# A change to a kernel

A Trainium2 kernel in raw Bass. Each change is traced through the code before it is run; then its result is given, and at the end why.

## The inputs

From the reference program:

~~~python
kernel_name = 'mk_lm_tower_d2_tok_ids256_r4_8c5da0'
~~~

The reference program's inputs, by name, type and shape:

~~~text
x: int32 [32, 512]
L0_tok_turns: float32 [50257, 4]
L0_tok_poly_coeffs: float32 [4, 5, 64]
L0_attn_Q: float32 [8, 64, 64]
L0_attn_E: float32 [8, 64, 64]
L0_ffn_gamma: float32 [64]
L0_ffn_beta: float32 [64]
L0_ffn_Wr: float32 [64, 8]
L0_ffn_br: float32 [8]
L0_ffn_W1: float32 [8, 64, 128]
L0_ffn_b1: float32 [8, 128]
L0_ffn_W2: float32 [8, 128, 64]
L0_ffn_b2: float32 [8, 64]
L1_attn_wq: float32 [1024, 64]
L1_attn_wkv: float32 [128, 64]
L1_attn_wo: float32 [64, 1024]
L1_attn_q_norm_w: float32 [64]
L1_attn_k_norm_w: float32 [64]
L1_ffn_attention_mask: float32 [8, 1, 1, 1024]
L1_ffn_wr: float32 [64, 1]
L1_ffn_br: float32 [1]
L1_ffn_w1: float32 [64, 256]
L1_ffn_b1: float32 [256]
L1_ffn_w2: float32 [256, 64]
L1_ffn_b2: float32 [64]
~~~

## The kernel

This version passes the check below. Parts that the changes do not touch are left out, as marked.

~~~python
from contextlib import ExitStack
import numpy as np
import concourse.bass as bass
# ... lines 4 to 9 stand in the diff
ACT = mybir.ActivationFunctionType
AX = mybir.AxisListType.X
P = 128
B, S, D = 32, 512, 64
NT = S // P
TURNS, DEG = 4, 5
# ... lines 16 to 18 left out
NE, HID = 8, 128
NQ = 16
NP = NQ // 2
FF = 256
FC = FF // P
KEEP = 255
EPS = 1e-5
RMS_EPS = 1.1920929e-07
NEG = -1e30
TAKEN = -3.0e38
QK = NQ + 1
VC = D + 1
BANK = 512
def wait(eng, sem, value):
    if isinstance(value, int) and value <= 0:
        return
    eng.wait_ge(sem, value)
def apart(eng, passed):
    eng.sem_inc(passed, 1)
def each(ap, n):
    return ap.unsqueeze(2).broadcast_to([ap.shape[0], ap.shape[1], n])
def flat(ap):
    return ap.rearrange("p a b -> p (a b)")
# ... lines 42 to 44 left out
def layernorm_dve(eng, b, src, cent, sq, st, dst, step, var_ready, rstd_ready, ready):
    base = LN_STEPS * b
    eng.tensor_reduce(st[:, 0, :], src, AX, ALU.add).then_inc(step, 1)
    eng.wait_ge(step, base + 1)
    eng.tensor_scalar(st[:, 1, :], st[:, 0, :], 1.0 / D, None, ALU.mult).then_inc(step, 1)
    eng.wait_ge(step, base + 2)
    eng.tensor_tensor(cent, src, each(st[:, 1, :], D), ALU.subtract).then_inc(step, 1)
    eng.wait_ge(step, base + 3)
    eng.tensor_tensor(sq, cent, cent, ALU.mult).then_inc(step, 1)
    eng.wait_ge(step, base + 4)
    eng.tensor_reduce(st[:, 2, :], sq, AX, ALU.add).then_inc(var_ready, 1)
    eng.wait_ge(rstd_ready, b + 1)
    for d in dst:
        last = eng.tensor_tensor(d, cent, each(st[:, 3, :], D), ALU.mult)
    last.then_inc(ready, 1)
def rstd_pool(eng, n, out, ssum, tmp, mhalf, width, eps, sum_ready, tmp_ready, ready, passed):
    eng.wait_ge(sum_ready, n + 1)
    apart(eng, passed)
    eng.tensor_scalar(tmp, ssum, 1.0 / width, eps, ALU.mult, ALU.add).then_inc(tmp_ready, 1)
    eng.wait_ge(tmp_ready, n + 1)
    eng.tensor_tensor(out, tmp, mhalf, ALU.pow).then_inc(ready, 1)
def batches(eng, body, first=0, last=B):
# ... lines 67 to 69 left out
def embed_attend_experts(nc, w, ids, turns, hid, psum):
    with ExitStack() as ctx:
        def sb(name, shape, dt=F32):
            return ctx.enter_context(nc.sbuf_tensor(name, shape, dt))
        def sem(name):
            return ctx.enter_context(nc.semaphore(name))
        def bank(n, lo, hi, parts=P):
# ... lines 77 to 161 left out
        passed_pool, passed_pe, passed_dve = (sem(f"s1_passed_{e}") for e in ("pool", "pe", "dve"))
# ... lines 163 to 188 left out
                pool.tensor_tensor(r, t, w["mhalf"][:, 0:NT], ALU.pow).then_inc(s_zvt, 1)
# ... lines 190 to 197 left out
                pool.tensor_tensor(t, t, w["mhalf"][:, 0:NT], ALU.pow).then_inc(s_zvt, 1)
# ... lines 199 to 211 left out
        def _(pe):
            def mm(out, lhsT, rhs, start=True, stop=True):
                return pe.matmul(out, lhsT, rhs, start=start, stop=stop)
# ... lines 215 to 226 left out
            def project(b):
                pe.wait_ge(s_r, b + 1)
                for j in range(NT):
                    last = pe.transpose(bank(0, j * P, j * P + P), r2[:, j, :, :].rearrange("p a b -> p (a b)"),
                                        w["ident"][:, :])
                last.then_inc(s_rT, 1)
                pe.wait_ge(s_rTs, b + 1)
                for p in range(HP0):
                    if p == 1:
                        wait(pe, s_Oms, NT * b)
                    if p >= 2:
                        pe.wait_ge(s_As, HP0 * b + p - 1)
                    mm(bank(1 + p % 2, 0, S), w["qw0"][:, p * P:(p + 1) * P], rT[0:D, :]).then_inc(s_A, 1)
            def attend(b, j):
# ... lines 241 to 270 left out
                dst = bank(0, 5 * D, 6 * D)
# ... lines 272 to 338 left out
        def _(act):
# ... lines 340 to 342 left out
            def project(b):
                act.wait_ge(s_rT, b + 1)
                act.copy(rT[:, :], bank(0, 0, S)).then_inc(s_rTs, 1)
                for p in range(HP0):
                    act.wait_ge(s_A, HP0 * b + p + 1)
                    act.copy(AT[:, p, :], bank(1 + p % 2, 0, S)).then_inc(s_As, 1)
# ... lines 349 to 357 left out
            def expert_input(b):
                act.wait_ge(s_zT, b + 1)
                wait(act, s_hT, NE * b)
                act.activation(xnT[:, :], bank(4, 0, S, D), ACT.Identity, bias=w["bet"][:, 0:1],
                               scale=w["gam"][:, 0:1]).then_inc(s_xn, 1)
# ... lines 363 to 399 left out
        def _(dve):
            def powers(b):
# ... lines 402 to 414 left out
                dve.tensor_scalar(tk[:, 4, :], gath[:, :], 0.0, 2.0, ALU.is_ge, ALU.mult).then_inc(s_tk, 1)
                dve.wait_ge(s_tk, base + 6)
                dve.scalar_tensor_tensor(xv[:, :, 1], tk[:, 4, :], -1.0, tk[:, 3, :], ALU.add, ALU.mult).then_inc(s_tk, 1)
                dve.wait_ge(s_tk, base + 7)
                dve.tensor_tensor(xv[:, :, 2], xv[:, :, 1], xv[:, :, 1], ALU.mult).then_inc(s_tk, 1)
                dve.wait_ge(s_tk, base + 8)
                dve.tensor_tensor(xv[:, :, 3], xv[:, :, 1], xv[:, :, 2], ALU.mult).then_inc(s_tk, 1)
                dve.tensor_tensor(xv[:, :, 4], xv[:, :, 2], xv[:, :, 2], ALU.mult).then_inc(s_xp, 1)
            def attend_input(b):
                dve.wait_ge(s_h0, b + 1)
                dve.tensor_copy(flat(h0[:, :, :]), bank(1, 0, NT * D)).then_inc(s_h0s, 1)
# ... lines 426 to 429 left out
            def attend(b, j):
# ... lines 431 to 433 left out
                dve.tensor_tensor(Om[:, j % 2, :, :], psum[:, 2 * BANK:4 * BANK].rearrange("p (h t) -> p h t", t=P),
                                  w["causal"][:, :].unsqueeze(1).broadcast_to([P, H0, P]), ALU.mult).then_inc(s_Oms, 1)
                if j >= 1:
# ... lines 437 to 439 left out
                    else:
                        dve.wait_ge(s_GE, 3 * b + j - 1)
                        dve.tensor_tensor(Gs[:, :], Gs[:, :], bank(0, 0, D, D), ALU.add).then_inc(s_Gs, 1)
            def residual(b, j):
                dve.wait_ge(s_att, NT * b + j + 1)
                dve.tensor_tensor(h1[:, j, :], h0[:, j, :], bank(0, 5 * D, 6 * D), ALU.add).then_inc(s_h1, 1)
# ... lines 446 to 450 left out
            def gate(b):
                base = GATE_STEPS * b
                dve.wait_ge(s_lg, b + 1)
                dve.tensor_tensor(lg[:, :, :], bank(4, 0, NT * NE).rearrange("p (a e) -> p a e", e=NE),
                                  w["br0"][:, :].unsqueeze(1).broadcast_to([P, NT, NE]), ALU.add).then_inc(s_gate, 1)
# ... lines 456 to 463 left out
                dve.tensor_tensor(gd[:, 0, :], top[:, :, 0], top[:, :, 1], ALU.subtract).then_inc(s_gd, 1)
# ... lines 465 to 472 left out
                dve.tensor_scalar(gd[:, 3, :], gd[:, 1, :], -0.5, 0.5, ALU.mult, ALU.add).then_inc(s_gate, 1)
                dve.wait_ge(s_gate, base + 3 + 2 * NT)
                for k in range(2):
                    dve.tensor_tensor(gw[:, 2 + k, :, :], gw[:, k, :, :], each(gd[:, 2 + k, :], NE),
                                      ALU.mult).then_inc(s_gate, 1)
                dve.wait_ge(s_gate, base + 5 + 2 * NT)
                wait(dve, s_wT, b)
                dve.tensor_tensor(wfull[:, :, :], gw[:, 2, :, :], gw[:, 3, :, :], ALU.add).then_inc(s_w, 1)
            def start_sum(b):
                dve.wait_ge(s_b2, b + 1)
                dve.tensor_tensor(flat(acc[:, :, :]), flat(h1[:, :, :]), bank(4, 2 * P, 2 * P + NT * D),
                                  ALU.add).then_inc(s_acc0, 1)
            def add_expert(b, e):
                dve.wait_ge(s_y, NE * b + e + 1)
                dve.tensor_tensor(ytmp[:, e % 2, :, :], bank(7, 0, NT * D).rearrange("p (a d) -> p a d", d=D),
                                  each(wfull[:, :, e], D), ALU.mult).then_inc(s_yt, 1)
                dve.wait_ge(s_yt, NE * b + e + 1)
                if e == 0:
                    dve.wait_ge(s_acc0, b + 1)
                else:
                    dve.wait_ge(s_acc, NE * b + e)
                dst = acc[:, :, :] if e < NE - 1 else row(hid, b)
                dve.tensor_tensor(dst, acc[:, :, :], ytmp[:, e % 2, :, :], ALU.add).then_inc(s_acc, 1)
# ... lines 496 to 501 left out
            def both(b):
# ... lines 503 to 507 left out
                for j in range(NT):
                    attend(b, j)
                    add_expert(b - 1, 2 * j)
                    residual(b, j)
# ... lines 512 to 517 left out
            start_sum(B - 1)
            for e in range(NE):
                add_expert(B - 1, e)
def windowed_attention(nc, w, hid, psum):
    with ExitStack() as ctx:
        def sb(name, shape, dt=F32):
# ... lines 524 to 555 stand in the diff
        s_sq = sem("s2_sq")
        s_ssum = sem("s2_ssum")
        s_sst = sem("s2_sst")
        s_rms = sem("s2_rms")
# ... lines 560 to 568 stand in the diff
        s_e = sem("s2_e")
        s_p = sem("s2_p")
        s_pv = sem("s2_pv")
        s_rcp = sem("s2_rcp")
        s_o = sem("s2_o")
        s_oT = sem("s2_oT")
# ... lines 575 to 699 stand in the diff
                pe.wait_ge(s_p, n + 1)
                wait(pe, s_o, n)
# ... lines 702 to 757 stand in the diff
                wait(act, s_ssum, n)
                wait(act, s_pv, NP * (n - 2))
                act.activation(sq[:, :, :], qk_ps, ACT.Square)
                act.copy(vv[:, j, 0:D], v_ps).then_inc(s_sq, 1)
# ... lines 762 to 778 stand in the diff
                    if c == 0:
# ... lines 780 to 880 stand in the diff
            return ctx.enter_context(nc.sbuf_tensor(name, shape, dt))
        def sem(name):
            return ctx.enter_context(nc.semaphore(name))
        def bank(n, lo, hi, parts=P):
            return psum[0:parts, n * BANK + lo:n * BANK + hi]
        lnc = sb("lnc3", [P, NT, D])
# ... lines 887 to 889 left out
        xT = sb("xT3", [D, S])
        gf = sb("gf", [P, FC, S])
        wcol = sb("wcol", [P, NT])
        yb = sb("yb", [P, NT, D])
        wrow = sb("wrow", [1, S])
# ... lines 895 to 898 left out
        s_x = sem("s3_x")
        s_base = sem("s3_base")
        s_xT = sem("s3_xT")
        s_xTs = sem("s3_xTs")
# ... lines 903 to 912 left out
        passed_pool, passed_pe, passed_dve = (sem(f"s3_passed_{e}") for e in ("pool", "pe", "dve"))
# ... lines 914 to 928 left out
        def _(pe):
            def transpose_x(b):
                pe.wait_ge(s_x, b + 1)
                wait(pe, s_xTs, b)
                apart(pe, passed_pe)
                for j in range(NT):
                    last = pe.transpose(bank(0, j * P, j * P + P, D), x3[:, j, :], w["ident"][:, :])
                last.then_inc(s_xT, 1)
            def feed(b):
                pe.wait_ge(s_xTs, b + 1)
# ... lines 939 to 942 left out
                pe.matmul(bank(7, 0, S, 1), w["wrf"][:, :], xT[:, :], start=True, stop=True).then_inc(s_w, 1)
                for c in range(FC):
                    wait(pe, s_g, FC * b)
                    pe.matmul(bank(1 + c, 0, S), w["w1f"][:, c * P:(c + 1) * P], xT[:, :], start=True,
                              stop=True).then_inc(s_h, 1)
            def out(b):
                pe.wait_ge(s_g, FC * b + FC)
# ... lines 950 to 966 left out
        def _(act):
            def copy_xT(b):
                act.wait_ge(s_xT, b + 1)
                wait(act, s_h, FC * b)
                act.copy(xT[:, :], bank(0, 0, S, D)).then_inc(s_xTs, 1)
            def feed(b):
                act.wait_ge(s_w, b + 1)
                wait(act, s_wall, 16 * b)
                act.activation(wrow[:, :], bank(7, 0, S, 1), ACT.Identity,
                               bias=w["brf"][0:1, 0:1]).then_inc(s_wrow, 1)
                for c in range(FC):
                    act.wait_ge(s_h, FC * b + c + 1)
                    wait(act, s_y, b)
                    act.activation(gf[:, c, :], bank(1 + c, 0, S), ACT.Gelu_apprx_tanh,
                                   bias=w["b1f"][:, c:c + 1]).then_inc(s_g, 1)
# ... lines 982 to 990 left out
        def _(dve):
            def norm(b):
                wait(dve, s_xT, b)
                layernorm_dve(dve, b, row(hid, b), lnc[:, :, :], lnq[:, :, :], lns, [x3[:, :, :]],
                              s_ln, s_var, s_rstd, s_x)
                dve.wait_ge(s_x, b + 1)
                dve.tensor_tensor(row(hid, b), row(hid, b), x3[:, :, :], ALU.add).then_inc(s_base, 1)
            def out(b):
                dve.wait_ge(s_w, b + 1)
                wait(dve, s_zw, b)
                dve.tensor_scalar(wcol[:, :], bank(6, 0, NT), w["brf"][:, 0:1], None, ALU.add).then_inc(s_wcol, 1)
                dve.wait_ge(s_y, b + 1)
                dve.tensor_tensor(yb[:, :, :], bank(5, 0, NT * D).rearrange("p (a d) -> p a d", d=D),
                                  w["b2f"][:, :].unsqueeze(1).broadcast_to([P, NT, D]), ALU.add).then_inc(s_yb, 1)
                dve.wait_ge(s_yb, b + 1)
                dve.tensor_tensor(row(zw, b), yb[:, :, :], each(wcol[:, :], D), ALU.mult).then_inc(s_zw, 1)
# ... lines 1007 to 1014 left out
def select_and_store(nc, w, hid, zw, wall, psum, out):
    OG = 4
    ROUNDS = (KEEP + 1) // 8
    with ExitStack() as ctx:
        def sb(name, shape, dt=F32):
            return ctx.enter_context(nc.sbuf_tensor(name, shape, dt))
        def sem(name):
            return ctx.enter_context(nc.semaphore(name))
# ... lines 1023 to 1029 left out
        add = sb("add", [P, 2, OG, NT, D])
# ... lines 1031 to 1040 left out
        passed_pool, passed_pe, passed_dve = (sem(f"s4_passed_{e}") for e in ("pool", "pe", "dve"))
        block = ctx.enter_context(nc.Block())
        @block.vector
        def _(dve):
# ... lines 1045 to 1065 left out
            dve.scalar_tensor_tensor(sel[:, :], work[:, :], TAKEN, drop[:, :], ALU.is_equal,
                                     ALU.subtract).then_inc(s_sel, 1)
            dve.wait_ge(s_selT, 1)
            dve.tensor_copy(selT[:, :, :].rearrange("p a b -> p (a b)"), psum[:, 0:NT * B]).then_inc(s_selTs, 1)
            dve.wait_ge(s_selTs, 1)
            for q in range(B // OG):
# ... lines 1072 to 1075 left out
                dve.tensor_tensor(add[:, q % 2, :, :, :], zw[:, rows, :, :], m, ALU.mult).then_inc(s_add, 1)
                dve.wait_ge(s_add, q + 1)
                dve.tensor_tensor(hid[:, rows, :, :], hid[:, rows, :, :], add[:, q % 2, :, :, :],
                                  ALU.add).then_inc(s_out, 1)
        @block.tensor
        def _(pe):
            pe.wait_ge(s_sel, 1)
            for j in range(NT):
                last = pe.transpose(psum[:, j * B:(j + 1) * B], sel[:, j * P:(j + 1) * P], w["ident"][0:B, 0:B])
# ... lines 1085 to 1088 left out
                sp.wait_ge(s_out, q + 1)
                sp.dma_start(out_v[:, q * OG:(q + 1) * OG, :, :].rearrange("p b j d -> p (b j) d"),
                             hid[:, q * OG:(q + 1) * OG, :, :].rearrange("p b j d -> p (b j) d")).then_inc(s_done, 16)
            sp.wait_ge(s_done, 16 * (B // OG))
SHAPES = {
    "ident": (P, [P]), "causal": (P, [P]), "wmask_f": (P, [2 * P]), "cos_t": (P, [NT, D]), "sin_t": (P, [NT, D // 2]),
# ... lines 1095 to 1102 stand in the diff
    with ExitStack() as ctx:
        def sb(name, shape, dt=F32):
            return ctx.enter_context(nc.sbuf_tensor(name, shape, dt))
        def sem(name):
            return ctx.enter_context(nc.semaphore(name))
        w = {}
        for name, (parts, free) in SHAPES.items():
            w[name] = sb("c_" + name, [parts] + free)
# ... lines 1111 to 1123 stand in the diff
                for name in SHAPES:
                    parts, free = SHAPES[name]
                    dst = w[name]
                    dst = dst[:, :] if len(free) == 1 else dst[:, :, :]
                    sp.dma_start(dst, a[name]).then_inc(s_load, 16)
            @block.vector
            def _(dve):
                dve.wait_ge(s_load, 16 * len(SHAPES))
# ... lines 1132 to 1138 stand in the diff
        select_and_store(nc, w, hid, zw, wall, psum, out)
def layouts(x):
    f = {k: np.asarray(v) for k, v in x.items()}
    t = np.arange(S, dtype=np.float32)[:, None]
    freq = np.float32(10000.0) ** (-2.0 * np.arange(D // 2, dtype=np.float32) / D)
    theta = (t * freq[None, :].astype(np.float32)).astype(np.float32)
    cos = np.cos(theta).astype(np.float32).reshape(NT, P, D // 2).transpose(1, 0, 2)
    sin = np.sin(theta).astype(np.float32).reshape(NT, P, D // 2).transpose(1, 0, 2)
    q, k = np.arange(P)[:, None], np.arange(2 * P)[None, :] - P
    b2p = np.zeros((NT, NE, NT, D), np.float32)
    for j in range(NT):
        b2p[j, :, j, :] = f["L0_ffn_b2"]
    arrays = {
        "ident": np.eye(P, dtype=np.float32),
        "causal": np.triu(np.ones((P, P), np.float32)),
        "wmask_f": np.where((k <= q) & (q - k <= P), 0.0, NEG).astype(np.float32),
        "cos_t": np.repeat(cos, 2, axis=2), "sin_t": sin, "nsin_t": -sin,
        "iota8": np.tile(np.arange(NE, dtype=np.float32), (P, 1)),
        "iota_row": np.tile(np.arange(S, dtype=np.float32), (B, 1)),
        "mhalf": np.full((P, QK), -0.5, np.float32),
        "coef": f["L0_tok_poly_coeffs"].reshape(NF, D),
        "qw0": f["L0_attn_Q"].transpose(1, 0, 2).reshape(D, H0 * D),
        "ew0": f["L0_attn_E"].transpose(2, 0, 1).reshape(D, H0 * D),
        "gam": f["L0_ffn_gamma"].reshape(D, 1), "bet": f["L0_ffn_beta"].reshape(D, 1),
# ... lines 1163 to 1172 stand in the diff
    }
    arrays = {k: np.ascontiguousarray(v) for k, v in arrays.items()}
    ids = np.ascontiguousarray(f["x"].reshape(B * NT, P).T)
    return arrays, ids, np.ascontiguousarray(f["L0_tok_turns"])
def kernel(**inputs):
    import concourse.bacc as bacc
# ... lines 1179 to 1188 left out
    out = nc.dram_tensor("out", (B, S, D), F32, kind="ExternalOutput").ap()
# ... lines 1190 to 1192 left out
~~~

## The check

Each version is built for the chip and then run in the instruction-level simulator with its race detector on. The run must end, and the outputs must be finite and agree with the reference within bounds. A version can fail by a data race, a semaphore race, a deadlock, NaN or inf, wrong values, a read of memory that it has not written, or a refusal by the build. The simulator fills memory that was never written with NaN and refuses most reads of bytes that still belong to an earlier tile.

## Change 1, to the kernel above

~~~diff
--- before.py
+++ after.py
@@ -4,6 +4,7 @@
 from concourse import mybir
 F32 = mybir.dt.float32
 BF16 = mybir.dt.bfloat16
+F16 = mybir.dt.float16
 I32 = mybir.dt.int32
 U32 = mybir.dt.uint32
 ALU = mybir.AluOpType
@@ -524,32 +525,35 @@
             return ctx.enter_context(nc.sbuf_tensor(name, shape, dt))
         def sem(name):
             return ctx.enter_context(nc.semaphore(name))
+        NPROB = 4
         lnc = sb("lnc2", [P, NT, D])
         lnq = sb("lnq2", [P, NT, D])
         lns = sb("lns2", [P, 5, NT])
         x2 = sb("x2", [P, NT, D])
-        xT = sb("xT", [D, S])
+        xs = sb("xs", [P, NT, 2, D], F16)
+        xsT = sb("xsT", [P, S], F16)
         sq = sb("sq", [P, QK, D])
         ss = sb("ss", [P, 3, QK])
         ra = sb("ra", [P, QK, D])
         rb = sb("rb", [P, QK, D])
         rc = sb("rc", [P, QK, D])
-        qn = sb("qn", [P, QK + 1, D])
-        qT = sb("qT", [P, 2, NP, P])
-        qTb = sb("qTb", [P, 2, NP, P], BF16)
-        kT = sb("kT", [P, S])
-        kTb = sb("kTb", [P, S], BF16)
+        qn = sb("qn", [P, QK, D])
+        qs = sb("qs", [P, NQ + 2, 2, D], F16)
+        qT = sb("qT", [P, 2, NQ * P], F16)
+        kT = sb("kT", [P, 2, S], F16)
         vv = sb("vv", [P, NT, VC])
         mb = sb("mb", [P, 2, NQ], BF16)
-        prob = sb("prob", [P, 2, 2, 2, P])
+        prob = sb("prob", [P, NPROB, 2, 2, P])
         rcp = sb("rcp", [P, 2, 2])
-        o = sb("o", [P, NQ, D])
+        o = sb("o", [P, 2, NQ, D])
         oT = sb("oT", [P, NP, P])
         s_ln = sem("s2_ln")
         s_var = sem("s2_var")
         s_vt = sem("s2_vt")
         s_rstd = sem("s2_rstd")
         s_x = sem("s2_x")
+        s_xh = sem("s2_xh")
+        s_xl = sem("s2_xl")
         s_xT = sem("s2_xT")
         s_xTs = sem("s2_xTs")
         s_qkv = sem("s2_qkv")
@@ -560,9 +564,10 @@
         s_rab = sem("s2_rab")
         s_rot = sem("s2_rot")
         s_qn = sem("s2_qn")
+        s_qh = sem("s2_qh")
+        s_qs = sem("s2_qs")
         s_qkT = sem("s2_qkT")
         s_qTs = sem("s2_qTs")
-        s_qTb = sem("s2_qTb")
         s_S1 = sem("s2_S1")
         s_m = sem("s2_m")
         s_ST = sem("s2_ST")
@@ -575,125 +580,128 @@
         s_oTs = sem("s2_oTs")
         s_y = sem("s2_y")
         s_h = sem("s2_h")
+        passed_pool, passed_pe = (sem(f"s2_passed_{e}") for e in ("pool", "pe"))
         proj = psum[:, 0:3 * BANK]
         qk_ps = proj[:, 0:QK * D].rearrange("p (h d) -> p h d", d=D)
         v_ps = proj[:, QK * D:(QK + 1) * D]
-        kT_ps = proj[:, 1152:1152 + P]
+        qT_ps = psum[:, 0:2 * BANK].bitcast(F16)
+        kT_ps = psum[:, 2 * BANK:2 * BANK + P].bitcast(F16)
         y_ps = proj[:, 1280:1280 + D]
         def blocks(j):
             return 2 if j > 0 else 1
-        def pair(bank):
-            return psum[:, bank * BANK:(bank + 2) * BANK].rearrange("p (h c) -> p h c", h=2)
-        def probs(j, i):
-            return prob[:, i % 2, :, :, :]
-        def tiles(eng, step, final):
-            def batch(b, last):
-                for j in range(NT):
-                    if j + 1 < NT:
-                        step(b, j, b, j + 1)
-                    elif not last:
-                        step(b, j, b + 1, 0)
-                    else:
-                        final(b, j)
-            batch(0, False)
+        def after(b, j, n):
+            if isinstance(b, int) and NT * b + j + n >= NT * B:
+                return None
+            return (b + (j + n) // NT, (j + n) % NT)
+        def tiles(eng, step):
+            for j in range(NT):
+                step(0, j)
             with eng.Fori(1, B - 1, 1) as b:
-                batch(b, False)
-            batch(B - 1, True)
-        passed_pool, passed_pe, passed_dve = (sem(f"s2_passed_{e}") for e in ("pool", "pe", "dve"))
+                for j in range(NT):
+                    step(b, j)
+            for j in range(NT):
+                step(B - 1, j)
         block = ctx.enter_context(nc.Block())
         @block.gpsimd
         def _(pool):
             def norm(b):
                 rstd_pool(pool, b, lns[:, 3, :], lns[:, 2, :], lns[:, 4, :], w["mhalf"][:, 0:NT], D, EPS,
                           s_var, s_vt, s_rstd, passed_pool)
-            def rotate(b, j):
+            def add_rotation(b, j):
                 n = NT * b + j
-                rstd_pool(pool, n, ss[:, 2, :], ss[:, 0, :], ss[:, 1, :], w["mhalf"][:, :], D, RMS_EPS,
+                pool.wait_ge(s_rab, n + 1)
+                wait(pool, s_qn, n)
+                pool.tensor_tensor(rc[:, :, :], ra[:, :, :], rb[:, :, :], ALU.add).then_inc(s_rot, 1)
+            def rms(b, j):
+                rstd_pool(pool, NT * b + j, ss[:, 2, :], ss[:, 0, :], ss[:, 1, :], w["mhalf"][:, :], D, RMS_EPS,
                           s_ssum, s_sst, s_rms, passed_pool)
-                pool.wait_ge(s_rab, n + 1)
-                pool.tensor_tensor(rc[:, :, :], ra[:, :, :], rb[:, :, :], ALU.add).then_inc(s_rot, 1)
-            def round_qk(b, j):
-                n = NT * b + j
-                pool.wait_ge(s_qTs, n + 1)
-                wait(pool, s_m, NP * (n - 1))
+            def window(b, j, i):
+                pool.wait_ge(s_e, NP * (NT * b + j) + i + 1)
                 apart(pool, passed_pool)
-                pool.tensor_copy(kTb[:, j * P:(j + 1) * P], kT[:, j * P:(j + 1) * P])
-                pool.tensor_copy(qTb[:, j % 2, :, :], qT[:, j % 2, :, :]).then_inc(s_qTb, 1)
-            def window(b, j, i):
-                n = NP * (NT * b + j) + i
-                pool.wait_ge(s_e, n + 1)
-                apart(pool, passed_pool)
-                p = probs(j, i)
+                p = prob[:, i % NPROB, :, :, :]
                 last = pool.affine_select(out=p[:, :, 0, :], in_=p[:, :, 0, :], compare_op=ALU.is_ge, fill=0.0, base=0,
                                           pattern=[[0, 2], [1, P]], channel_multiplier=-1)
                 if blocks(j) == 2:
                     last = pool.affine_select(out=p[:, :, 1, :], in_=p[:, :, 1, :], compare_op=ALU.is_ge, fill=0.0,
                                               base=0, pattern=[[0, 2], [-1, P]], channel_multiplier=1)
                 last.then_inc(s_p, 1)
-            def step(b, j, nb, nj):
-                if nj == 0:
-                    norm(nb)
-                for i in range(3):
+            def step(b, j):
+                nxt, ahead = after(b, j, 1), after(b, j, 2)
+                for i in range(NP):
                     window(b, j, i)
-                rotate(nb, nj)
-                for i in range(3, NP):
-                    window(b, j, i)
-                round_qk(nb, nj)
+                    if i == 0 and nxt is not None:
+                        rms(*nxt)
+                    if i == 6 and j == 1 and ahead is not None and after(b, j, 3) is not None:
+                        norm(after(b, j, 3)[0])
+                    if i == 7 and ahead is not None:
+                        add_rotation(*ahead)
             norm(0)
-            rotate(0, 0)
-            round_qk(0, 0)
-            tiles(pool, step, lambda b, j: [window(b, j, i) for i in range(NP)])
+            add_rotation(0, 0)
+            rms(0, 0)
+            add_rotation(0, 1)
+            tiles(pool, step)
         @block.tensor
         def _(pe):
             def mm(out, lhsT, rhs, start=True, stop=True):
                 return pe.matmul(out, lhsT, rhs, start=start, stop=stop, skip_group_check=True)
             def transpose_x(b):
-                pe.wait_ge(s_x, b + 1)
-                wait(pe, s_oTs, 2 * NT * b - 2)
+                pe.wait_ge(s_xl, b + 1)
+                wait(pe, s_qTs, NT * b - 1)
                 apart(pe, passed_pe)
                 for j in range(NT):
-                    last = pe.transpose(proj[0:D, j * P:(j + 1) * P], x2[:, j, :], w["ident"][:, :])
+                    last = pe.transpose(psum[:, j * P // 2:(j + 1) * P // 2].bitcast(F16),
+                                        xs[:, j, :, :].rearrange("p a b -> p (a b)"), w["identh"][:, :])
                 last.then_inc(s_xT, 1)
             def project(b, j):
                 n = NT * b + j
                 pe.wait_ge(s_xTs, b + 1)
+                wait(pe, s_qTs, max(n - 1, 1) if isinstance(n, int) and n else n - 1)
+                t = xsT[:, j * P:(j + 1) * P]
+                for c in range(2):
+                    mm(proj[:, c * BANK:(c + 1) * BANK], t, w["wqh"][:, c * BANK:(c + 1) * BANK], True, False)
+                    mm(proj[:, c * BANK:(c + 1) * BANK], t, w["wql"][:, c * BANK:(c + 1) * BANK], False, True)
+                mm(proj[:, 2 * BANK:2 * BANK + 2 * D], t, w["wkvh"][:, :], True, False)
+                mm(proj[:, 2 * BANK:2 * BANK + 2 * D], t, w["wkvl"][:, :], False, True).then_inc(s_qkv, 1)
+            def transpose_qk(b, j):
+                n = NT * b + j
+                pe.wait_ge(s_qs, n + 1)
                 wait(pe, s_oTs, 2 * n - 2)
                 wait(pe, s_h, n - 1)
-                wait(pe, s_qTs, n)
-                t = xT[:, j * P:(j + 1) * P]
-                mm(proj[:, 0:BANK], t, w["wq1"][:, 0:BANK])
-                mm(proj[:, BANK:2 * BANK], t, w["wq1"][:, BANK:2 * BANK])
-                mm(proj[:, 2 * BANK:2 * BANK + 2 * D], t, w["wkv"][:, :]).then_inc(s_qkv, 1)
-            def transpose_qk(b, j):
-                n = NT * b + j
-                pe.wait_ge(s_qn, n + 1)
-                for i in range(NP):
-                    pe.transpose(proj[:, i * P:(i + 1) * P], flat(qn[:, 2 * i:2 * i + 2, :]), w["ident"][:, :])
-                pe.transpose(kT_ps, flat(qn[:, NQ:NQ + 2, :]), w["ident"][:, :]).then_inc(s_qkT, 1)
+                for h in range(NQ):
+                    pe.transpose(qT_ps[:, h * P:(h + 1) * P], flat(qs[:, h, :, :]), w["identh"][:, :])
+                for k in range(2):
+                    last = pe.transpose(kT_ps[:, k * P:(k + 1) * P], flat(qs[:, NQ + k, :, :]), w["identh"][:, :])
+                last.then_inc(s_qkT, 1)
             def scores(b, j, i):
                 n = NP * (NT * b + j) + i
                 if i == 0:
-                    pe.wait_ge(s_qTb, NT * b + j + 1)
-                wait(pe, s_m, n)
+                    pe.wait_ge(s_qTs, NT * b + j + 1)
+                wait(pe, s_m, n - 1)
                 keys = P * blocks(j)
-                first = P * (2 - blocks(j))
+                dst = psum[:, (3 + i % 2) * BANK:(3 + i % 2) * BANK + 2 * keys].rearrange("p (h k) -> p h k", h=2)
+                mm(dst, w["identb"][:, :],
+                   w["wmask"][:, 2 * P - keys:2 * P].unsqueeze(1).broadcast_to([P, 2, keys]), True, False)
                 for hh in range(2):
-                    dst = pair(3)[:, hh, 0:keys]
-                    c = slice(hh * D, hh * D + D)
-                    mm(dst, w["identb"][:, :], w["wmask"][:, first:2 * P], True, False)
-                    last = mm(dst, qTb[c, j % 2, i, :], kTb[c, (j + 1) * P - keys:(j + 1) * P], False, True)
+                    h = 2 * i + hh
+                    last = mm(dst[:, hh, :], qT[:, j % 2, h * P:(h + 1) * P], kT[:, 0, (j + 1) * P - keys:(j + 1) * P],
+                              False, True)
                 last.then_inc(s_S1, 1)
             def shifted(b, j, i):
                 n = NP * (NT * b + j) + i
                 pe.wait_ge(s_m, n + 1)
-                wait(pe, s_e, n)
+                wait(pe, s_e, n - 1)
                 for hh in range(2):
-                    c = slice(hh * D, hh * D + D)
-                    shift = mb[:, j % 2, 2 * i + hh:2 * i + hh + 1].broadcast_to([P, P])
-                    for k in range(blocks(j)):
-                        dst = pair(5)[:, hh, k * P:(k + 1) * P]
-                        mm(dst, kT[c, (j - k) * P:(j - k + 1) * P], qT[c, j % 2, i, :], True, False)
-                        last = mm(dst, shift, w["nidentb"][:, :], False, True)
+                    h = 2 * i + hh
+                    lo = (5 + i % 2) * BANK + hh * 2 * P
+                    nb = blocks(j)
+                    mm(psum[:, lo:lo + nb * P].rearrange("p (k t) -> p k t", t=P),
+                       mb[:, j % 2, h:h + 1].broadcast_to([P, P]),
+                       w["nidentb"][:, :].unsqueeze(1).broadcast_to([P, nb, P]), True, False)
+                    for k in range(nb):
+                        dst = psum[:, lo + k * P:lo + (k + 1) * P]
+                        for part in range(2):
+                            last = mm(dst, kT[:, part, (j - k) * P:(j - k + 1) * P], qT[:, j % 2, h * P:(h + 1) * P],
+                                      False, part == 1)
                 last.then_inc(s_ST, 1)
             def weigh(b, j, i):
                 n = NP * (NT * b + j) + i
@@ -702,56 +710,67 @@
                 for hh in range(2):
                     lo = 7 * BANK + hh * VC
                     for k in range(blocks(j)):
-                        last = mm(psum[:, lo:lo + VC], probs(j, i)[:, hh, k, :], vv[:, j - k, :], k == 0,
+                        last = mm(psum[:, lo:lo + VC], prob[:, i % NPROB, hh, k, :], vv[:, j - k, :], k == 0,
                                   k == blocks(j) - 1)
                 last.then_inc(s_pv, 1)
-            def heads(b, j, mid):
-                scores(b, j, 0)
-                for i in range(NP):
-                    if i + 1 < NP:
-                        scores(b, j, i + 1)
-                    shifted(b, j, i)
-                    if i >= 1:
-                        weigh(b, j, i - 1)
-                    if i == 5 and mid is not None:
-                        mid()
-                weigh(b, j, NP - 1)
-            def output(b, j):
+            def transpose_out(b, j):
                 n = NT * b + j
                 pe.wait_ge(s_o, NP * (n + 1))
+                wait(pe, s_rab, n + 3 if after(b, j, 2) is not None else 0)
                 for c in range(2):
                     for i in range(NP // 2):
                         h = 2 * (c * NP // 2 + i)
                         last = pe.transpose(proj[:, c * BANK + i * P:c * BANK + (i + 1) * P],
-                                            flat(o[:, h:h + 2, :]), w["ident"][:, :])
+                                            flat(o[:, j % 2, h:h + 2, :]), w["ident"][:, :])
                     last.then_inc(s_oT, 1)
+            def output(b, j):
+                n = NT * b + j
                 for c in range(2):
                     pe.wait_ge(s_oTs, 2 * n + c + 1)
                     for i in range(c * NP // 2, (c + 1) * NP // 2):
                         last = mm(y_ps, oT[:, i, :], w["wo1"][:, i, :], i == 0, i == NP - 1)
                 last.then_inc(s_y, 1)
-            def step(b, j, nb, nj):
-                n = NT * b + j
-                if nj == 0:
-                    transpose_x(nb)
-                project(nb, nj)
-                def mid():
-                    transpose_qk(nb, nj)
-                heads(b, j, mid)
-                pe.wait_ge(s_qTs, n + 2)
-                output(b, j)
-            def final(b, j):
-                heads(b, j, None)
-                output(b, j)
+            def step(b, j):
+                first = isinstance(b, int) and b == 0 and j == 0
+                nxt, ahead = after(b, j, 1), after(b, j, 2)
+                prev = (b - 1, NT - 1) if j == 0 else (b, j - 1)
+                for i in range(NP):
+                    if i + 2 < NP:
+                        scores(b, j, i + 2)
+                    elif nxt is not None:
+                        scores(*nxt, i + 2 - NP)
+                    shifted(b, j, i)
+                    if i >= 2:
+                        weigh(b, j, i - 2)
+                    elif not first:
+                        weigh(*prev, i + NP - 2)
+                    if i == 2 and not first:
+                        transpose_out(*prev)
+                    if i == 3 and not first:
+                        output(*prev)
+                    if i == 4 and nxt is not None:
+                        transpose_qk(*nxt)
+                    if i == 5 and ahead is not None:
+                        if ahead[1] == 0:
+                            transpose_x(ahead[0])
+                        project(*ahead)
             transpose_x(0)
             project(0, 0)
             transpose_qk(0, 0)
-            tiles(pe, step, final)
+            project(0, 1)
+            scores(0, 0, 0)
+            scores(0, 0, 1)
+            tiles(pe, step)
+            weigh(B - 1, NT - 1, NP - 2)
+            weigh(B - 1, NT - 1, NP - 1)
+            transpose_out(B - 1, NT - 1)
+            output(B - 1, NT - 1)
         @block.scalar
         def _(act):
             def copy_xT(b):
                 act.wait_ge(s_xT, b + 1)
-                act.copy(xT[:, :], proj[0:D, 0:S]).then_inc(s_xTs, 1)
+                wait(act, s_qkv, NT * b)
+                act.copy(xsT[:, :], psum[:, 0:S // 2].bitcast(F16)).then_inc(s_xTs, 1)
             def squares(b, j):
                 n = NT * b + j
                 act.wait_ge(s_qkv, n + 1)
@@ -762,17 +781,17 @@
             def copy_qk(b, j):
                 n = NT * b + j
                 act.wait_ge(s_qkT, n + 1)
-                act.activation(flat(qT[:, j % 2, :, :]), proj[:, 0:NP * P], ACT.Copy, scale=w["qscale"][:, 0:1])
-                act.activation(kT[:, j * P:(j + 1) * P], kT_ps, ACT.Copy, scale=w["knw"][:, 0:1]).then_inc(s_qTs, 1)
+                wait(act, s_ST, NP * (n - 1))
+                act.copy(qT[:, j % 2, :], qT_ps)
+                act.copy(kT[:, :, j * P:(j + 1) * P], kT_ps.rearrange("p (k t) -> p k t", t=P)).then_inc(s_qTs, 1)
             def exps(b, j, i):
                 n = NP * (NT * b + j) + i
                 act.wait_ge(s_ST, n + 1)
-                wait(act, s_pv, n - 1)
-                n_k = blocks(j)
-                act.activation(probs(j, i)[:, :, 0:n_k, :],
-                               pair(5)[:, :, 0:n_k * P].rearrange("p h (k t) -> p h k t", t=P),
+                wait(act, s_pv, n - NPROB + 1)
+                src = psum[:, (5 + i % 2) * BANK:(6 + i % 2) * BANK].rearrange("p (h k t) -> p h k t", h=2, t=P)
+                act.activation(prob[:, i % NPROB, :, 0:blocks(j), :], src[:, :, 0:blocks(j), :],
                                ACT.Exp).then_inc(s_e, 1)
-            def output(b, j):
+            def copy_out(b, j):
                 n = NT * b + j
                 for c in range(2):
                     act.wait_ge(s_oT, 2 * n + c + 1)
@@ -780,101 +799,142 @@
                         wait(act, s_y, n)
                     act.copy(flat(oT[:, c * NP // 2:(c + 1) * NP // 2, :]),
                              proj[:, c * BANK:(c + 1) * BANK]).then_inc(s_oTs, 1)
-            def step(b, j, nb, nj):
-                if nj == 0:
-                    copy_xT(nb)
-                squares(nb, nj)
+            def step(b, j):
+                first = isinstance(b, int) and b == 0 and j == 0
+                nxt, ahead = after(b, j, 1), after(b, j, 2)
+                prev = (b - 1, NT - 1) if j == 0 else (b, j - 1)
                 for i in range(NP):
                     exps(b, j, i)
-                    if i == 6:
-                        copy_qk(nb, nj)
-                output(b, j)
-            def final(b, j):
-                for i in range(NP):
-                    exps(b, j, i)
-                output(b, j)
+                    if i == 2 and not first:
+                        copy_out(*prev)
+                    if i == 4 and nxt is not None:
+                        copy_qk(*nxt)
+                    if i == 5 and ahead is not None:
+                        if ahead[1] == 0:
+                            copy_xT(ahead[0])
+                        squares(*ahead)
             copy_xT(0)
             squares(0, 0)
             copy_qk(0, 0)
-            tiles(act, step, final)
+            squares(0, 1)
+            tiles(act, step)
+            copy_out(B - 1, NT - 1)
         @block.vector
         def _(dve):
             def norm(b):
-                wait(dve, s_xT, b)
+                wait(dve, s_xl, b)
                 layernorm_dve(dve, b, row(hid, b), lnc[:, :, :], lnq[:, :, :], lns, [x2[:, :, :]],
                               s_ln, s_var, s_rstd, s_x)
-            def rotate(b, j):
+            def split_x(b):
+                dve.wait_ge(s_x, b + 1)
+                wait(dve, s_xT, b)
+                dve.tensor_copy(xs[:, :, 0, :], x2[:, :, :]).then_inc(s_xh, 1)
+                dve.wait_ge(s_xh, b + 1)
+                dve.tensor_tensor(xs[:, :, 1, :], x2[:, :, :], xs[:, :, 0, :], ALU.subtract).then_inc(s_xl, 1)
+            def rotate_cos(b, j):
                 n = NT * b + j
                 dve.wait_ge(s_sq, n + 1)
                 wait(dve, s_rot, n)
+                dve.tensor_tensor(ra[:, :, :], qk_ps, w["cos_t"][:, j, :].unsqueeze(1).broadcast_to([P, QK, D]),
+                                  ALU.mult)
+            def rotate_sin(b, j):
                 even = qk_ps[:, :, 0::2]
                 odd = qk_ps[:, :, 1::2]
-                dve.tensor_tensor(ra[:, :, :], qk_ps, w["cos_t"][:, j, :].unsqueeze(1).broadcast_to([P, QK, D]),
-                                  ALU.mult)
                 dve.tensor_tensor(rb[:, :, 0::2], odd, w["nsin_t"][:, j, :].unsqueeze(1).broadcast_to([P, QK, D // 2]),
                                   ALU.mult)
                 dve.tensor_tensor(rb[:, :, 1::2], even, w["sin_t"][:, j, :].unsqueeze(1).broadcast_to([P, QK, D // 2]),
                                   ALU.mult).then_inc(s_rab, 1)
+            def sum_squares(b, j):
+                n = NT * b + j
+                dve.wait_ge(s_sq, n + 1)
                 dve.tensor_reduce(ss[:, 0, :], sq[:, :, :], AX, ALU.add).then_inc(s_ssum, 1)
             def normalise(b, j):
                 n = NT * b + j
                 dve.wait_ge(s_rot, n + 1)
                 dve.wait_ge(s_rms, n + 1)
+                dve.tensor_tensor(qn[:, 0:NQ, :], rc[:, 0:NQ, :], each(ss[:, 2, 0:NQ], D), ALU.mult)
+                dve.scalar_tensor_tensor(qn[:, NQ, :], rc[:, NQ, :], ss[:, 2, NQ:QK], w["kscale"][:, :],
+                                         ALU.mult, ALU.mult).then_inc(s_qn, 1)
+            def split_high(b, j):
+                n = NT * b + j
+                dve.wait_ge(s_qn, n + 1)
                 wait(dve, s_qkT, n)
-                dve.tensor_tensor(qn[:, 0:QK, :], rc[:, :, :], each(ss[:, 2, :], D), ALU.mult)
-                dve.tensor_tensor(qn[:, QK:QK + 1, :], rc[:, NQ:QK, :], each(ss[:, 2, NQ:QK], D),
-                                  ALU.mult).then_inc(s_qn, 1)
+                dve.tensor_copy(qs[:, 0:NQ, 0, :], qn[:, 0:NQ, :])
+                dve.tensor_copy(qs[:, NQ, :, :], qn[:, NQ:QK, :].broadcast_to([P, 2, D])).then_inc(s_qh, 1)
+            def split_low(b, j):
+                n = NT * b + j
+                dve.wait_ge(s_qh, n + 1)
+                dve.tensor_tensor(qs[:, 0:NQ, 1, :], qn[:, 0:NQ, :], qs[:, 0:NQ, 0, :], ALU.subtract)
+                dve.tensor_tensor(qs[:, NQ + 1, :, :], qn[:, NQ:QK, :].broadcast_to([P, 2, D]), qs[:, NQ, :, :],
+                                  ALU.subtract).then_inc(s_qs, 1)
             def maximum(b, j, i):
                 n = NP * (NT * b + j) + i
                 dve.wait_ge(s_S1, n + 1)
                 if i == 0:
                     wait(dve, s_ST, n - NP)
-                dve.tensor_reduce(mb[:, j % 2, 2 * i:2 * i + 2],
-                                  pair(3)[:, :, 0:P * blocks(j)], AX, ALU.max).then_inc(s_m, 1)
+                src = psum[:, (3 + i % 2) * BANK:(3 + i % 2) * BANK + 2 * P * blocks(j)]
+                dve.tensor_reduce(mb[:, j % 2, 2 * i:2 * i + 2], src.rearrange("p (h k) -> p h k", h=2), AX,
+                                  ALU.max).then_inc(s_m, 1)
             def divide(b, j, i):
                 n = NP * (NT * b + j) + i
                 dve.wait_ge(s_pv, n + 1)
                 if i == 0:
-                    wait(dve, s_oT, 2 * (NT * b + j))
-                pv = psum[:, 7 * BANK:7 * BANK + 2 * VC].rearrange(
-                    "p (h c) -> p h c", c=VC)
+                    wait(dve, s_oT, 2 * (NT * b + j) - 2)
+                pv = psum[:, 7 * BANK:7 * BANK + 2 * VC].rearrange("p (h c) -> p h c", c=VC)
                 dve.reciprocal(rcp[:, i % 2, :], pv[:, :, D]).then_inc(s_rcp, 1)
                 dve.wait_ge(s_rcp, n + 1)
-                dve.tensor_tensor(o[:, 2 * i:2 * i + 2, :], pv[:, :, 0:D], each(rcp[:, i % 2, :], D),
+                dve.tensor_tensor(o[:, j % 2, 2 * i:2 * i + 2, :], pv[:, :, 0:D], each(rcp[:, i % 2, :], D),
                                   ALU.mult).then_inc(s_o, 1)
             def residual(b, j):
                 dve.wait_ge(s_y, NT * b + j + 1)
                 dst = row(hid, b)[:, j, :]
                 dve.tensor_tensor(dst, dst, y_ps, ALU.add).then_inc(s_h, 1)
-            def heads(b, j, early, mid):
-                maximum(b, j, 0)
-                maximum(b, j, 1)
-                if early is not None:
-                    early()
-                for i in range(2, NP):
-                    maximum(b, j, i)
-                    divide(b, j, i - 2)
-                    if i == 4 and mid is not None:
-                        mid()
-                divide(b, j, NP - 2)
-                divide(b, j, NP - 1)
-            def step(b, j, nb, nj):
-                if nj == 0:
-                    norm(nb)
-                def early():
-                    rotate(nb, nj)
-                def mid():
-                    normalise(nb, nj)
-                heads(b, j, early, mid)
-                residual(b, j)
-            def final(b, j):
-                heads(b, j, None, None)
-                residual(b, j)
+            def step(b, j):
+                first = isinstance(b, int) and b == 0 and j == 0
+                nxt, ahead = after(b, j, 1), after(b, j, 2)
+                prev = (b - 1, NT - 1) if j == 0 else (b, j - 1)
+                for i in range(NP):
+                    if i + 2 < NP:
+                        maximum(b, j, i + 2)
+                    elif nxt is not None:
+                        maximum(*nxt, i + 2 - NP)
+                    if i >= 2:
+                        divide(b, j, i - 2)
+                    elif not first:
+                        divide(*prev, i + NP - 2)
+                    if i == 2 and nxt is not None:
+                        normalise(*nxt)
+                    if i == 3 and nxt is not None:
+                        split_high(*nxt)
+                        split_low(*nxt)
+                    if i == 3 and not first:
+                        residual(*prev)
+                    if i == 5 and j == 1 and after(b, j, 3) is not None:
+                        norm(after(b, j, 3)[0])
+                        split_x(after(b, j, 3)[0])
+                    if i == 6 and ahead is not None:
+                        rotate_cos(*ahead)
+                    if i == 7 and ahead is not None:
+                        rotate_sin(*ahead)
+                        sum_squares(*ahead)
             dve.memset(vv[:, :, D:VC], 1.0)
             norm(0)
-            rotate(0, 0)
+            split_x(0)
+            rotate_cos(0, 0)
+            rotate_sin(0, 0)
+            sum_squares(0, 0)
             normalise(0, 0)
-            tiles(dve, step, final)
+            split_high(0, 0)
+            split_low(0, 0)
+            rotate_cos(0, 1)
+            rotate_sin(0, 1)
+            sum_squares(0, 1)
+            maximum(0, 0, 0)
+            maximum(0, 0, 1)
+            tiles(dve, step)
+            divide(B - 1, NT - 1, NP - 2)
+            divide(B - 1, NT - 1, NP - 1)
+            residual(B - 1, NT - 1)
 def feed_forward(nc, w, hid, zw, wall, w_dram, psum):
     with ExitStack() as ctx:
         def sb(name, shape, dt=F32):
@@ -1095,8 +1155,8 @@
     "nsin_t": (P, [NT, D // 2]), "iota8": (P, [NE]), "iota_row": (B, [S]), "mhalf": (P, [QK]),
     "coef": (NF, [D]), "qw0": (D, [H0 * D]), "ew0": (D, [H0 * D]), "gam": (D, [1]), "bet": (D, [1]),
     "wr0": (D, [NE]), "br0": (P, [NE]), "w1e": (D, [NE, HID]), "b1e": (P, [NE]), "w2e": (P, [NE, D]),
-    "b2p": (NT * NE, [NT, D]), "wq1": (D, [NQ * D]), "wkv": (D, [2 * D]), "wo1": (P, [NP, D]), "qnw": (P, [1]),
-    "knw": (P, [1]), "wrf": (D, [1]), "brf": (P, [1]), "w1f": (D, [FF]), "b1f": (P, [FC]), "w2f": (P, [FC, D]),
+    "b2p": (NT * NE, [NT, D]), "wq1": (P, [NQ * D]), "wkv": (P, [2 * D]), "wo1": (P, [NP, D]), "qnw": (P, [D]),
+    "knw": (P, [D]), "wrf": (D, [1]), "brf": (P, [1]), "w1f": (D, [FF]), "b1f": (P, [FC]), "w2f": (P, [FC, D]),
     "b2f": (P, [D]),
 }
 def tower(nc, a, ids, turns, out):
@@ -1111,13 +1171,18 @@
         w["identb"] = sb("identb", [P, P], BF16)
         w["nidentb"] = sb("nidentb", [P, P], BF16)
         w["wmask"] = sb("wmask", [P, 2 * P], BF16)
-        w["qscale"] = sb("qscale", [P, 1])
+        w["identh"] = sb("identh", [P, P], F16)
+        w["kscale"] = sb("kscale", [P, D])
+        for name, cols in (("wq", NQ * D), ("wkv", 2 * D)):
+            w[name + "h"] = sb(name + "h", [P, cols], F16)
+            w[name + "l"] = sb(name + "l", [P, cols], F16)
         hid = sb("hid", [P, B, NT, D])
         zw = sb("zw", [P, B, NT, D])
         wall = sb("wall", [B, S])
         w_dram = nc.dram_tensor("router_weights", (B, S), F32).ap()
         psum = ctx.enter_context(nc.psum_tensor("psum", [P, 8 * BANK], F32))
         s_load = sem("s_load")
+        s_high = sem("s_high")
         with nc.Block() as block:
             @block.sync
             def _(sp):
@@ -1132,7 +1197,14 @@
                 dve.tensor_copy(w["identb"][:, :], w["ident"][:, :])
                 dve.tensor_scalar(w["nidentb"][:, :], w["ident"][:, :], -1.0, None, ALU.mult)
                 dve.tensor_copy(w["wmask"][:, :], w["wmask_f"][:, :])
-                dve.tensor_scalar(w["qscale"][:, :], w["qnw"][:, :], float(D) ** -0.5, None, ALU.mult)
+                dve.tensor_copy(w["identh"][:, :], w["ident"][:, :])
+                dve.scalar_tensor_tensor(w["kscale"][:, :], w["qnw"][:, :], float(D) ** -0.5, w["knw"][:, :],
+                                         ALU.mult, ALU.mult)
+                dve.tensor_copy(w["wqh"][:, :], w["wq1"][:, :])
+                dve.tensor_copy(w["wkvh"][:, :], w["wkv"][:, :]).then_inc(s_high, 1)
+                dve.wait_ge(s_high, 1)
+                dve.tensor_tensor(w["wql"][:, :], w["wq1"][:, :], w["wqh"][:, :], ALU.subtract)
+                dve.tensor_tensor(w["wkvl"][:, :], w["wkv"][:, :], w["wkvh"][:, :], ALU.subtract)
         embed_attend_experts(nc, w, ids, turns, hid, psum)
         windowed_attention(nc, w, hid, psum)
         feed_forward(nc, w, hid, zw, wall, w_dram, psum)
@@ -1163,10 +1235,9 @@
         "wr0": f["L0_ffn_Wr"], "br0": np.tile(f["L0_ffn_br"], (P, 1)),
         "w1e": f["L0_ffn_W1"].transpose(1, 0, 2), "b1e": f["L0_ffn_b1"].T,
         "w2e": f["L0_ffn_W2"].transpose(1, 0, 2), "b2p": b2p.reshape(NT * NE, NT, D),
-        "wq1": f["L1_attn_wq"].T, "wkv": f["L1_attn_wkv"].T,
+        "wq1": np.tile(f["L1_attn_wq"].T, (2, 1)), "wkv": np.tile(f["L1_attn_wkv"].T, (2, 1)),
         "wo1": f["L1_attn_wo"].T.reshape(NP, P, D).transpose(1, 0, 2),
-        "qnw": np.tile(f["L1_attn_q_norm_w"], 2).reshape(P, 1),
-        "knw": np.tile(f["L1_attn_k_norm_w"], 2).reshape(P, 1),
+        "qnw": np.tile(f["L1_attn_q_norm_w"], (P, 1)), "knw": np.tile(f["L1_attn_k_norm_w"], (P, 1)),
         "wrf": f["L1_ffn_wr"], "brf": np.tile(f["L1_ffn_br"], (P, 1)),
         "w1f": f["L1_ffn_w1"], "b1f": f["L1_ffn_b1"].reshape(FC, P).T,
         "w2f": f["L1_ffn_w2"].reshape(FC, P, D).transpose(1, 0, 2), "b2f": np.tile(f["L1_ffn_b2"], (P, 1)),
~~~

### Trace

1. The hunks, in order.
   - Header: `F16` added.
   - Stage-2 buffers: `xs`, `xsT`, `qs`, `qT`, `kT` become float16. `prob` gets 4 slots and `o` 2. `s_xh`, `s_xl`, `s_qh`, `s_qs` are added and `s_qTb` is removed.
   - PSUM views: `qT_ps` is banks 0-1 as f16, `kT_ps` is the first 128 words of bank 2, and `y_ps` stays at words 1280..1343 of `proj`, in bank 2.
   - Helpers: `after`, and a new `tiles` with a two-tile lookahead.
   - Pool: rounding removed; `add_rotation` and `rms` are split.
   - PE: f16 hi/lo matmuls. Scores alternate banks 3/4, shifted scores alternate banks 5/6, and weigh uses bank 7. Order inside a step is new.
   - ACT and DVE: copies, exps, split and rotation are re-ordered to match.
   - Setup: f16 weights, `identh`, `kscale`, `s_high`; shapes and layouts of `wq1`, `wkv`, `qnw`, `knw`.

2. Shapes and legality. `qT_ps` is 2 × 512 words = 2048 f16 values, and 16 heads × 128 fill it exactly. `kT_ps` is 128 words = 256 f16, two blocks of 128. Transposes have f16 input and f16 output; the Trainium skill's PSUM page allows a transpose to write the input dtype uncast, and aligned even runs land correctly. Each projection matmul writes at most 512 columns in one bank. `wq1` is tiled to 128 rows, matching the hi/lo rows of `xsT`. Closed.

3. New names written before use. `identh`, `kscale`, `wqh`, `wkvh` are written in the setup block. `wql` and `wkvl` come after `dve.wait_ge(s_high, 1)`, whose increment is on the later of the two copies. The stage blocks follow that block. Closed.

4. Prologue waits.
   - DVE runs `norm(0)`, `split_x(0)`, then `rotate_cos(0, 0)` on `s_sq` 1.
   - PE waits `s_xl` 1, transposes, ACT copies, PE projects tile 0.
   - Pool `add_rotation(0, 0)` needs `s_rab` 1, and `rms` needs `s_ssum` 1. DVE `normalise` gives `s_qn` 1, and the splits give `s_qs` 1.
   - PE `transpose_qk(0, 0)` gives `s_qkT` 1, and ACT `copy_qk` gives `s_qTs` 1.
   - PE `project(0, 1)` has n=1: `max(n - 1, 1)` is 1, so it waits for `s_qTs` 1.

   No cycle. That last wait is the one needed, because tile 0's transposes lie in banks 0-2 and tile 1's projection overwrites them.

5. Does the projection of later tiles also wait for the copy of the transposes that it overwrites? Take PE step 0 (b=0, j=0; nxt is tile 1, ahead is tile 2).
   - At i=4: `transpose_qk(*nxt)` writes tile 1 into `qT_ps` and `kT_ps`, banks 0-2, and raises `s_qkT` to 2.
   - At i=5: `project(*ahead)` with n=2 writes banks 0, 1 and 2.
   - The reader is ACT's `act.copy(qT[:, j % 2, :], qT_ps)` and the `kT` copy, run for tile 1 after `act.wait_ge(s_qkT, n + 1)`. Its completion raises `s_qTs` to 2.
   - The wait in `project` is `max(n - 1, 1)` = 1 for n=2. That value was reached by tile 0's copy before step 0 began. The needed value is 2.

   The printed wait does not order the projection after the copy.

6. Could another PE wait between the two imply it? Between `transpose_qk(1)` and `project(2)` PE runs `scores(0,0,7)`, `shifted(0,0,5)`, `weigh(0,0,3)`.
   - `scores` index 7 waits `s_m` ≥ 6, so maximum 5 has finished. DVE issues that at its i=3; nothing there depends on `copy_qk(1)`.
   - `shifted` index 5 waits `s_m` ≥ 6 and `s_e` ≥ 4. The fourth exp is i=3 on ACT; `copy_qk(*nxt)` is issued after exp i=4, so it is later.
   - `weigh` index 3 waits `s_p` ≥ 4 and `s_o` ≥ 3. Pool's window 3 depends on exp 3. Divide 2 depends on weigh 2. Neither depends on exp 4 or the copy.
   - `project` also waits `s_xTs` ≥ 1, already met for batch 0.

   No chain reaches `s_qTs` 2. The first wait that does is `scores(*nxt, 0)` at i=6, after the projection.

7. A middle trip. In the loop n is symbolic, so the wait is `n - 1`. At step t, n=t+2 and the wait is for t+1, meaning tiles 0 to t were copied. Tile t+1's transposes, written at i=4 of the same step, need t+2. At a batch boundary `transpose_x(b)` waits `NT * b - 1`, again one short: at t=2, batch 1, it waits 3, while tile 3's copy gives 4. It overwrites bank 0 before that copy is ordered. The last trip, t=126, has `ahead` None and projects nothing; t=125 has the same gap.

8. Can the two overlap in time? PE and ACT are separate queues. ACT must read 2048 elements of `qT_ps` and 256 of `kT_ps`. The ScalarE page gives about 0.833 ns per element, so about 1.9 µs after the transposes finish, and exp 4 may delay its start. PE has only a few small matmuls on waits already near satisfied. Matmul writes in banks 0-2 can therefore meet the ACT reads. The PSUM page also names a TensorE write against a ScalarE read in one bank and quadrant as a collision. The missing edge exists on every schedule.

9. Remaining places on banks 0-2. `transpose_out(prev)` in step 1 has n=0 and waits `s_rab` 3: tile 2's rotation has read the projection, and its `s_sq` wait covers ACT's reads. `transpose_qk(t+1)` waits `s_oTs` ≥ 2t and `s_h` ≥ t, so the copies and residual of tile t-1 are finished. Those close.

10. Rings.
    - `prob` has 4 slots; `exps` waits `s_pv` ≥ n-3, so slot n-4 was consumed.
    - Score banks alternate; `scores` waits `s_m` ≥ n-1, so the maximum two back is done.
    - Shifted banks: `s_e` ≥ n-1 likewise.
    - `qT` slot and `kT` column: `copy_qk` waits `s_ST` ≥ 8(n-1), so every tile up to n-2 has been used.
    - `vv`: `s_pv` ≥ 8(n-2) covers tile n-3, the last user of the slot.
    - `ss`: `sum_squares` for t+2 follows `normalise` of t+1 on DVE, which waited for `s_rms`.

    All close, and no wait is circular.

11. Weighing. Build and prologue show no fault, and no deadlock appears. The first fault met is in step 0: `project(0, 2)` writes banks 0-2 while ACT's `copy_qk(0, 1)` reads them, with the wait one count short. `transpose_x` repeats it at each batch boundary. Wrong scores could also follow, but the unordered PSUM access is reported first. Forecast: a data race.

Verdict before the run: it fails with a data race (chance of passing: 5 in 100).

### Result

The version failed with a data race.

~~~text
PsumBankConflict: PSUM bank conflict (core 0): Activation READ(psum) and the earlier PE WRITE(psum) both use PSUM bank 0, partitions 0-31, and nothing orders them: the earlier instruction is PE instruction #5178 and engine Activation is only synchronized with PE instructions through #5165.
Prior Instruction I-2526 :  PE Matmult out=[dt.float32@psum_set:[[4096, 128], [1, 512]]] in=[dt.float16@wql_set:[[1024, 128], [1, 512]], dt.float16@xsT_set+256:[[512, 128], [1, 128]]] start_tensor_calc=False stop_tensor_calc=True tile_size=(128, 128) tile_position=(0, 0) 
Current Instruction I-5143 : ACT TensorCopy wait:S[s2_qkT]>=2 out=[dt.float16@qT_set+2048:[[4096, 128], [1, 2048]]] in=[dt.float16@psum_set:[[8192, 128], [1, 2048]]] 
~~~

## Trying a fix

Steps 5 and 7 found this. PE #5178 is the `wql` projection of tile 2 into bank 0; the ACT read waiting `s2_qkT` >= 2 is `copy_qk(0, 1)` into `qT`. Both `s_qTs` waits in `project` and `transpose_x` must count one copy more.

~~~diff
--- before.py
+++ after.py
@@ -647,5 +647,5 @@
             def transpose_x(b):
                 pe.wait_ge(s_xl, b + 1)
-                wait(pe, s_qTs, NT * b - 1)
+                wait(pe, s_qTs, NT * b)
                 apart(pe, passed_pe)
                 for j in range(NT):
@@ -656,5 +656,5 @@
                 n = NT * b + j
                 pe.wait_ge(s_xTs, b + 1)
-                wait(pe, s_qTs, max(n - 1, 1) if isinstance(n, int) and n else n - 1)
+                wait(pe, s_qTs, n)
                 t = xsT[:, j * P:(j + 1) * P]
                 for c in range(2):
~~~

`project` for tile n now waits for n copies, the last being that of tile n-1, and `transpose_x` waits likewise before bank 0. The stricter wait adds a possible cycle, but `copy_qk` needs only exp 4 and transposes that PE issued at i=4, so none forms. Tile 0 still skips the wait. A later fault in the new order, or float16 accuracy, could have been hidden; the other waits recount cleanly, so a pass is likely. Chance of passing: 85 in 100.

The patched version passed the check.

The pass bears out the `project` repair and shows no hidden fault; the patched version was not run on a chip. It cures the race, giving up only the unsafe overlap of tile t+2's projection, and of `transpose_x` at a batch boundary, with tile t+1's copy. The `transpose_x` hunk mends the other place, but no run tested it alone. "`copy_qk` needs only exp 4 and transposes" is false: it also has `wait(act, s_ST, NP * (n - 1))`, already met there. For n=1 the old count was already right.

## Why change 1 failed

The rule, from the code and the message: the writer of a reused PSUM region must be ordered after the last reader of what the region held, here by its own wait or by another that implies it.

Before the change, `project` had `wait(pe, s_qTs, n)`. PE also ran `pe.wait_ge(s_qTs, n + 2)` before `output`, which covered the next step's `transpose_x`.

A chip would be exposed too: the copy can read projection data in place of transposes, and the Trainium skill's PSUM page says simultaneous TensorE write and ScalarE read of one bank and quadrant raises `PSUM_COLLISION`.

The trace in hindsight. The forecast was right. Step 5 decided it: wait value 1 against a needed 2. Step 6 correctly ruled out the other PE waits. Step 7 has one slip, which changes nothing: it calls t=126 the last trip, but the 32 × 4 tiles end at t=127, and `ahead` is None at both. Its second place, `transpose_x` at a batch boundary (3 where tile 3's copy gives 4), is mended in the patched version; its failure was not run. The pass is consistent with the closures in steps 4, 9 and 10. The overlap in step 8 rests on an estimate of PE's remaining work, a guess the finding does not need.

To carry over. When a pipeline change alters when a producer writes a shared PSUM bank, recount the waits that order it against the last reader of what the bank now holds, using the first real tile numbers and the batch boundary.
